# A change to a kernel

A Trainium2 kernel in raw Bass. Each change is traced through the code before it is run; then its result is given, and at the end why.

## The inputs

From the reference program:

~~~python
kernel_name = 'mk_adaln_d1_jaxref_r4_a59ed6'
~~~

The reference program's inputs, by name, type and shape:

~~~text
L0_attn_x: float32 [1, 2048, 1024]
L0_attn_A_log: float32 [1024, 16]
L0_attn_D: float32 [1024]
L0_attn_x_proj_w: float32 [64, 1024]
L0_attn_dt_proj_w: float32 [1024, 32]
L0_attn_dt_proj_b: float32 [1024]
L0_ffn_gate_w: float32 [2752, 1024]
L0_ffn_up_w: float32 [2752, 1024]
L0_ffn_down_w: float32 [1024, 2752]
L0_ffn_gate_a: float32 [16, 1024]
L0_ffn_gate_b: float32 [2752, 16]
L0_ffn_up_a: float32 [16, 1024]
L0_ffn_up_b: float32 [2752, 16]
L0_ffn_down_a: float32 [16, 2752]
L0_ffn_down_b: float32 [1024, 16]
L0_c: float32 [1, 1024]
L0_wmod: float32 [1024, 6144]
~~~

## The kernel

This version passes the check below. Parts that the changes do not touch are left out, as marked.

~~~python
from contextlib import ExitStack
import concourse.bass as bass
from concourse import mybir
ALU = mybir.AluOpType
ACT = mybir.ActivationFunctionType
F32 = mybir.dt.float32
F32R = mybir.dt.float32r
P = 128
D = 1024
ND = D // P
TOKENS = 2048
CH = [256, 320, 368, 368, 368, 368]
CHUNKS = len(CH)
AT = [sum(CH[:c]) for c in range(CHUNKS)]
TM = max(CH)
assert sum(CH) == TOKENS and 2 * CH[0] <= 512
NS = 16
RANK = 32
HID = 2752
NH = -(-HID // P)
LORA = 16
LORA_AT = HID % P
EPS = 1e-5
PAIRS = ND // 2
GROUPS = NS * PAIRS
# ... lines 26 to 28 left out
ROOTS = [(-1.009357380, 1.051701750), (2.321705430, 0.657580490), (0.082258520, 1.804857290), (1.424749690, 1.643818170)]
RS = LOG1P[-1] ** 0.125
FACTORS = [(-RS * re, (RS * im) ** 2) for re, im in ROOTS]
NF = len(FACTORS)
MOD_ORDER = [1, 0, 2, 3, 4, 5]
CA, SA, GA, SB, CB, GB = range(6)
MOD_COLS = 256
MOD_BLOCKS = 6 * D // MOD_COLS
MOD_SLOTS = 5
MOD_LATE = 3
MOD_EACH = D // MOD_COLS
ROW_SLOTS = 2
BY_VECTOR = [0, 3, 5, 8, 10]
BY_GPSIMD = [1, 4, 9]
BY_TENSOR = [2, 6, 7] + list(range(11, MOD_BLOCKS))
LATES = [range(0, 4), range(4, 6), range(6, 7), range(7, 8), range(8, 12)] + [range(b, b + 1) for b in range(12, MOD_BLOCKS)]
GATE_LATE = 4
MOD_HOMES = {5: "y1", 6: "y2", 7: "ring", 8: "hb1"}
def mod_slot(b):
    if b < 8:
        return b
    return 8 if b == 11 else (b - 8) % MOD_LATE if b < 11 else (b - 12) % MOD_LATE
def mod_before(b):
    return ([None] + [x for x in range(b) if mod_slot(x) == mod_slot(b)])[-1]
def mod_nth(b):
    return len([x for x in range(b + 1) if mod_slot(x) == mod_slot(b)])
def mod_next(b):
    return next((x for x in range(b + 1, MOD_BLOCKS) if mod_slot(x) == mod_slot(b)), None)
def late_of(b):
    return [b in late for late in LATES].index(True)
PARTS = [(0, 7), (7, 14), (14, NH)]
PART_MAX = 8
UNITS = [("lora_a", 0, 0)]
# ... lines 62 to 65 left out
NU = len(UNITS)
BOTH = max(u for u, unit in enumerate(UNITS) if unit[0] == "both")
HALF = HID % P
assert 2 * HALF == P
GU_COLS = (ND + 1) * P
TD_COLS = LORA_AT + LORA
SLOT = GU_COLS
W_SLOTS, RAW_SLOTS, BANKS = 4, 2, 4
PREP_SLOTS = W_SLOTS
AHEAD_HI, AHEAD_LO = 3, 2
RING, C_SLOTS = 4, 3
RING_FIRST = 5
C_IN_ROWS = C_SLOTS * TM // CH[0]
BC0, BC1, DA0, DA1 = range(4)
def unit_at(*unit):
    return UNITS.index(unit)
def lo_cols(u):
    kind, part, _ = UNITS[u]
    n = PARTS[part][1] - PARTS[part][0]
    return {"lora_a": ND * P, "gate": GU_COLS, "up": GU_COLS, "both": GU_COLS, "lora_down": n * TD_COLS, "down": n * P}[kind]
def raw_cols(u):
    return min(lo_cols(u), ND * P)
def passes(u):
    kind, part, _ = UNITS[u]
    n = PARTS[part][1] - PARTS[part][0]
    return {"lora_a": 3 * ND, "gate": 3 * ND + 1, "up": 3 * ND + 1, "both": 3 * ND + 1}.get(kind, 3 * n)
LN_ORDER = [(0, 0), (0, 1), (1, 0)] + [x for c in range(1, CHUNKS) for x in ([(0, c + 1)] if c + 1 < CHUNKS else []) + [(1, c)]]
def ln_index(k, c):
    return LN_ORDER.index((k, c))
def group_id(c, n):
    return GROUPS * c + n
def state_of(c, n):
    return divmod(n, PAIRS) if c else (n % NS, n // NS)
def rows_before(c):
    return 0 if c == 0 else GROUPS + NS * (c - 1)
def row_id(c, n):
    return n if c == 0 else rows_before(c) + n // PAIRS
def row_state(k):
    return (0, k % NS) if k < GROUPS else (1 + (k - GROUPS) // NS, (k - GROUPS) % NS)
def c_copies(k):
    return min(k + 1, NS) if k < GROUPS else NS + k - GROUPS + 1
def c_is_kept(k):
    return NS <= k < GROUPS
def last_group_of_row(k):
    if k < GROUPS:
        return k
    c, s = divmod(k - GROUPS, NS)
    return group_id(c + 1, PAIRS * s + PAIRS - 1)
def v_time(n):
    return (n + 151) / 960
LEADS = [7] + [11] * (CHUNKS - 1)
HEAD_AT = {17: [("sum", 0)], 18: [("sum2", 0)], 19: [("cen", 0), ("cen", 1)], 20: [("cen", 2), ("cen", 3)], 21: [("sq", 0)], 22: [("sq2", 0)], 24: [("rstd", 0)],
# ... lines 118 to 120 left out
    for k, kind in enumerate(("dt", "sp", "soft", "u", "keep")):
        HEAD_AT.setdefault(33 + 3 * i + k - (k > 2), []).append((kind, i))
TAIL_AT = {1: [("sum", 0), ("sum2", 0)], 3: [("cen", 0), ("cen", 1)], 4: [("cen", 2), ("cen", 3)], 5: [("sq", 0), ("sq2", 0)], 7: [("rstd", 0)],
           8: [("norm", 0), ("norm", 1), ("aff", 0)], 9: [("aff", 1), ("norm", 2), ("norm", 3)], 10: [("aff", 2), ("aff", 3)]}
TAIL_FIRST = {0: [("sum", 0)], 1: [("sum2", 0)], 2: [("cen", i) for i in range(PAIRS)], 3: [("sq", 0), ("sq2", 0)], 4: [("rstd", 0)],
              5: [("norm", 0), ("norm", 1), ("aff", 0), ("norm", 2), ("norm", 3), ("aff", 1)], 6: [("aff", 2), ("aff", 3)]}
FOLD_FROM = 3
HEAD_FOLDED = {n: [x for x in at if x[0] not in ("sum", "sum2", "cen", "sq", "sq2")] for n, at in HEAD_AT.items()}
# ... lines 129 to 131 left out
def folded(k, c):
    return k == 0 and c >= FOLD_FROM
WHOLE = ("sum", "sum2", "sq", "sq2", "rstd")
def head(c, n):
    out = []
    for kind, i in (HEAD_FOLDED if c >= FOLD_FROM else HEAD_AT).get(n, []):
        if kind in WHOLE:
            out.append((kind, 0, c))
        elif kind in ("cen", "norm", "aff"):
            out.append((kind, 0, c, i))
        elif kind in ("proj", "xs"):
            out.append((kind, c))
        else:
            out.append((kind, c, i))
    return out
def tail(c, n):
    return [(kind, 1, c) if kind in WHOLE else (kind, 1, c, i) for kind, i in (TAIL_AT if c else TAIL_FIRST).get(n, [])]
def weight(p):
    kind = p[0]
    if kind == "grp":
        return 3 * v_time(0) + 5.3 * CH[p[1]] / 960 + 0.3
    if kind in ("cen", "norm"):
# ... lines 154 to 161 left out
def tail_pieces(c):
    out = []
    for n in range(LEADS[c]):
        out += [(("grp", c + 1, n), 0)] if c + 1 < CHUNKS else [((None,), 3)]
        out += [(p, 0) for p in tail(c, n)]
    return out
def period_pieces(c):
    if c + 1 == CHUNKS:
        return []
    out = []
    for n in range(LEADS[c], GROUPS):
        out.append((("grp", c + 1, n), 0))
        if c + 2 < CHUNKS:
            out += [(p, 0) for p in head(c + 2, n)]
    out += tail_pieces(c + 1)
    return [(p, w or weight(p)) for p, w in out]
OTF = [u for u in range(NU) if u % 3 == 1]
PREP = [u for u in range(NU) if u not in OTF]
NPREP = len(PREP)
PREP_BEFORE = 2
PREP_BUFFERS = RAW_SLOTS + MOD_SLOTS - MOD_LATE
def raw_of_prep(i):
    return i % RAW_SLOTS if i < PREP_BEFORE else (i - PREP_BEFORE + RAW_SLOTS) % PREP_BUFFERS
def raw_before(i):
    return ([None] + [x for x in range(i) if raw_of_prep(x) == raw_of_prep(i)])[-1]
def raw_nth(i):
    return len([x for x in range(i + 1) if raw_of_prep(x) == raw_of_prep(i)])
def raw_next(i):
    return next((x for x in range(i + 1, NPREP) if raw_of_prep(x) == raw_of_prep(i)), None)
def first_pieces():
    preps = iter(range(PREP_BEFORE))
    def prep():
        return [("prep", next(preps))]
    def row(b):
        return [("row", b), ("row2", b)]
    def cols(*blocks):
        return [("col", b) for b in blocks]
    def cen(k, c):
        return [("cen", k, c, q) for q in range(PAIRS)]
    out = [("vrow", 0), ("vcopy", 0), ("grow", 1), ("sum", 0, 0), ("sum2", 0, 0)] + cen(0, 0) + row(2) + [("rowc", 2), ("sq", 0, 0), ("sq2", 0, 0)]
    out += [("vrow", 3), ("vcopy", 3), ("grow", 4)] + cols(0, 1, 2, 3) + [("vrow", 5), ("rstd", 0, 0), ("late", 0), ("vcopy", 5), ("consts",)]
    out += [("norm", 0, 0, q) for q in range(PAIRS)] + row(6) + [("rowc", 6)] + cols(4, 5) + [("late", 1), ("aff", 0, 0, 0), ("aff", 0, 0, 1)]
    out += row(7) + [("rowc", 7)] + cols(6) + [("late", 2), ("aff", 0, 0, 2)] + cols(7) + [("late", 3), ("aff", 0, 0, 3), ("dtw",)]
    out += [("vrow", 8), ("vcopy", 8), ("grow", 9), ("proj", 0), ("xs", 0), ("vrow", 10), ("lx", 1), ("dt", 0, 0), ("dt", 0, 1)]
    out += row(11) + [("sp", 0, 0), ("sp", 0, 1), ("vcopy", 10), ("rowc", 11)] + cols(8, 9, 10, 11) + [("soft", 0, 0), ("keep", 0, 0), ("soft", 0, 1), ("keep", 0, 1)]
    out += [("late", 4), ("mod", 1), ("ini", 0, 0), ("u", 0, 0), ("u", 0, 1)] + prep() + [("first",)] + prep()
    a = MOD_EACH
    at = {}
    for i, n in zip(range(2, ND), (0, 3, 6, 9, 12, 15)):
        for k, kind in zip((0, 1, 3, 4), ("dt", "sp", "soft", "keep")):
            at.setdefault(n + k, []).append((kind, 0, i))
        if i % 2 == 0:
            at[n].append(("ini", 0, i // 2))
        at[n + 3].append(("u", 0, i))
    for j, b in enumerate(range(3 * a, 6 * a)):
        for k, kind in enumerate(("row", "row2", "rowc", "col", "late")):
            at.setdefault(5 + 4 * j + max(0, k - (k > 1)), []).append((kind, late_of(b) if kind == "late" else b))
        at.setdefault(j if j < MOD_LATE else 7 + 4 * (j - MOD_LATE), []).append(("lmod", b))
    at.setdefault(5 + 4 * (3 * a), []).append(("mod", 2))
    last, done = 62, PREP_BEFORE
    for n in range(GROUPS):
        out.append(("grp", 0, n))
# ... lines 224 to 238 left out
FIRST = first_pieces()
SCAN_SHARE = 0.985
LAST_LORA = unit_at("lora_down", len(PARTS) - 1, 0)
LATE_PIECES = [LAST_LORA + 1, LAST_LORA + 2]
def pieces_at(c):
    pieces = period_pieces(c)
    total, full = sum(w for _, w in pieces), sum(passes(u) for u in range(NU))
    at, done, u, ended = [[] for _ in range(NU)], 0.0, 0, passes(0)
    for piece, w in pieces:
        while u + 1 < NU and done / total * SCAN_SHARE * full >= ended:
            u += 1
            ended += passes(u)
        if piece[0] is not None:
            at[u].append(piece)
        done += w
    return at
PIECES = [pieces_at(c) for c in range(CHUNKS)]
def bank_plan():
    order = list(FIRST)
    for c in range(CHUNKS):
        for u in range(NU):
            order += [("unit", c, u)] + PIECES[c][u] if u in LATE_PIECES else PIECES[c][u] + [("unit", c, u)]
    place = {item: i for i, item in enumerate(order)}
    held = range(place["first",], place["evac", PAIRS - 1] + 1)
    def free_at(item):
        kind = item[0]
        if kind == "unit":
            g = item[1] * NU + item[2] + (2 if UNITS[item[2]][0] == "gate" or item[2] in (LAST_LORA, LAST_LORA + 1) else 1)
            return place.get(("unit", *divmod(g, NU)), len(order))
        if kind in ("sum", "sq"):
            return place[("cen" if kind == "sum" else "norm", *item[1:], PAIRS - 1)]
        if kind == "proj":
            return place["xs", item[1]]
        if kind == "dt":
            return max(place["u", item[1], item[2]], place["keep", item[1], item[2]])
        if kind == "vrow":
            return place["vcopy", item[1]]
        if kind == "row":
            return place["rowc", item[1]]
        return place["mod", 1] if late_of(item[1]) == GATE_LATE else place["late", late_of(item[1])]
    bank, before, last = {}, {}, [None] * BANKS
    for i, item in enumerate(order):
        if item[0] not in ("unit", "sum", "sq", "proj", "dt", "vrow", "row", "col"):
            continue
        if item[0] == "col" and item[1] > LATES[late_of(item[1])][0]:
            continue
        end = free_at(item)
        free = [b for b in range(BANKS) if (last[b] is None or free_at(last[b]) < i) and not (b == 0 and (i in held or end in held))]
        assert free, item
        b = min(free, key=lambda b: -1 if last[b] is None else free_at(last[b]))
        bank[item], before[item], last[b] = b, last[b], item
    return bank, before
BANK, BEFORE = bank_plan()
def build(nc, x_t, mod_w, cT, ident, x_proj, dt_proj, dt_bias, a_log, d_vec, w_la, w_gu, w_td, w_dn, out_t):
    w_dram = nc.dram_tensor("w_scratch", (NU, P, 2, SLOT), F32, kind="Internal").ap()
    with ExitStack() as ctx:
        def sb(name, shape, dt=F32, to=ctx):
            return to.enter_context(nc.sbuf_tensor(name, shape, dt))
        def sem(name):
            return ctx.enter_context(nc.semaphore(name))
        y = sb("y", [P, 3, ND, TM])
        hb = sb("hb", [P, 2, ND, TM])
# ... lines 301 to 303 left out
        xs = sb("xs", [P, 2, TM], F32R)
# ... lines 305 to 316 left out
        sel = sb("sel", [P, 64], F32R)
# ... lines 318 to 335 left out
        FP = ctx.enter_context(nc.psum_tensor("FP", [P, BANKS, 512], F32))
        SC = ctx.enter_context(nc.psum_tensor("SC", [P, 4, 512], F32))
# ... lines 338 to 349 left out
        pe_b, pe_c, pe_y, pe_unit = sem("b_ready"), sem("c_ready"), sem("y_summed"), sem("unit_done")
# ... lines 351 to 353 left out
        a_ini, a_keep = sem("h_times_d_ready"), sem("dt_kept")
        a_da = [sem(f"decay{a}_ready") for a in range(2)]
        a_bc, a_save = sem("c_copied"), sem("state_kept")
# ... lines 357 to 362 left out
        v_xs, v_soft, v_add, v_u = sem("xs_split"), sem("factor_used"), sem("dt_ready"), sem("u_ready")
        v_dbx, v_ev = sem("dbx_ready"), sem("y_evacuated")
# ... lines 365 to 369 left out
        N_CONST = 4 * 16
        dtw = dtb[:, 1, :, :].rearrange("p k t -> p (k t)")[:, 0:D]
        def pair(t, q, T):
            return t[:, 2 * q:2 * q + 2, 0:T]
        def pair_of(t, c, q):
            return t[:, c % 2, 2 * q:2 * q + 2, 0:CH[c]]
        def tile_of(t, c, i):
            return t[:, c % 2, i, 0:CH[c]]
        def bank_of(*item):
            return FP[:, BANK[item], 0:CH[item[2] if item[0] in ("sum", "sq") else item[1]]]
        def bank_free(engine, *item):
            user = BEFORE[item]
            if user is None:
                return
            kind = user[0]
            if kind == "unit":
                engine.wait_ge(v_used, user[1] * NU + user[2] + 1)
            elif kind == "sum":
                engine.wait_ge(v_cen, PAIRS * (ln_index(user[1], user[2]) + 1))
            elif kind == "sq":
                engine.wait_ge(v_norm, PAIRS * (ln_index(user[1], user[2]) + 1))
            elif kind == "proj":
                engine.wait_ge(v_xs, user[1] + 1)
            elif kind == "dt":
                engine.wait_ge(a_keep, ND * user[1] + user[2] + 1)
                engine.wait_ge(v_u, ND * user[1] + user[2] + 1)
            elif kind == "vrow":
                engine.wait_ge(a_acc, BY_VECTOR.index(user[1]) + 1)
            elif kind == "row":
                engine.wait_ge(a_row, BY_TENSOR.index(user[1]) + 1)
            else:
                engine.wait_ge(v_late, late_of(user[1]) + 1)
        def group_after(c, n):
            if n + 1 < GROUPS:
                return c, n + 1
            return (c + 1, 0) if c + 1 < CHUNKS else None
        def loads_until(g):
            return len([k for k in range(g % W_SLOTS, g + 1, W_SLOTS) if k not in OTF])
        def preps_stored(engine):
            for s in range(PREP_SLOTS):
                engine.wait_ge(d_kept[s], 16 * len(range(s, NPREP, PREP_SLOTS)))
        def ypair(c, q):
            return y[:, c % 3, 2 * q:2 * q + 2, 0:CH[c]]
        def over_pair(bank):
            return bank.unsqueeze(1).to_broadcast([P, 2, bank.shape[1]])
        def modc(which, i):
            return mod[:, which, i:i + 1]
        def prep_ready(engine, i):
            engine.wait_ge(g_prep, i + 1)
        def preps_done(engine):
            engine.wait_ge(g_prep, NPREP)
        def prep_raw(i):
            s = raw_of_prep(i)
            if s < RAW_SLOTS:
                return raw[:, s, :]
            return modw[:, MOD_LATE + s - RAW_SLOTS, :, :].rearrange("p k t -> p (k t)")[:, 0:SLOT]
        def mod_block(b):
            home = MOD_HOMES.get(mod_slot(b))
            if home is None:
                return modw[:, mod_slot(b), :, :]
            whole = {"y1": y[:, 1, :, :].rearrange("p k t -> p (k t)"), "y2": y[:, 2, :, :].rearrange("p k t -> p (k t)"),
                     "ring": ring[:, :, :, :].rearrange("p r a t -> p (r a t)"), "hb1": hb[:, 1, :, :].rearrange("p k t -> p (k t)")}[home]
            return whole[:, 0:ND * MOD_COLS].rearrange("p (k t) -> p k t", k=ND)
        def mod_used(engine, b):
            if b in BY_VECTOR:
                engine.wait_ge(v_acc, ND * (BY_VECTOR.index(b) + 1))
            elif b in BY_GPSIMD:
                engine.wait_ge(g_acc, 4 * (BY_GPSIMD.index(b) + 1))
            else:
                engine.wait_ge(pe_row, BY_TENSOR.index(b) + 1)
        def decays(c, n, a):
            if c == 0:
                return SC[:, DA0 + n % 2, a * CH[0]:(a + 1) * CH[0]]
            return SC[:, DA0 + a, 0:CH[c]]
        def c_of(k):
            c, _ = row_state(k)
            if c == 0:
                s = k % NS
                if s < C_IN_ROWS:
                    return c_row[:, :, :].rearrange("p s t -> p (s t)")[:, s * CH[0]:(s + 1) * CH[0]]
                if s == C_IN_ROWS:
                    return tda[:, 0:CH[0]]
                at = (s - C_IN_ROWS - 1) * CH[0]
                return y[:, 2, :, :].rearrange("p k t -> p (k t)")[:, at:at + CH[0]]
            return c_row[:, (k - GROUPS) % C_SLOTS, 0:CH[c]]
        def y_summed(engine, c):
            if c == 0:
                engine.wait_ge(v_ev, PAIRS)
            else:
                engine.wait_ge(g_add, GROUPS * c)
        def ring_of(c, n):
            if c == 0:
                at = n % RING_FIRST * 2 * CH[0]
                return ring[:, :, :, :].rearrange("p r a t -> p (r a t)")[:, at:at + 2 * CH[0]].rearrange("p (a t) -> p a t", a=2)
            return ring[:, n % RING, :, 0:CH[c]]
        def ring_free(engine, c, n):
            if c == 0 and n >= RING_FIRST:
                engine.wait_ge(pe_y, n - RING_FIRST + 1)
            elif c == 1 and n < RING:
                engine.wait_ge(pe_y, min(GROUPS, GROUPS - 2 + n))
            elif c:
                engine.wait_ge(g_add, group_id(c, n) - RING - GROUPS + 1)
        def unit_weights(u):
            kind, part, j = UNITS[u]
            k0, k1 = PARTS[part]
            return {"lora_a": lambda: w_la, "gate": lambda: w_gu[j, 0], "up": lambda: w_gu[j, 1], "both": lambda: w_gu[j, 0],
                    "lora_down": lambda: w_td[:, k0:k1, :], "down": lambda: w_dn[j, :, k0:k1, :]}[kind]()
        def shaped(dst, src):
            return dst if len(src.shape) == 2 else dst.rearrange("p (k m) -> p k m", k=src.shape[1])
# ... lines 479 to 481 left out
            def load_mod(b):
                if mod_before(b) is not None:
                    mod_used(sp, mod_before(b))
                sp.dma_start(mod_block(b), mod_w[b]).then_inc(d_mod[mod_slot(b)], 16)
            def load_prep(i):
                u = PREP[i]
                if raw_before(i) is not None:
                    prep_ready(sp, raw_before(i))
                elif raw_of_prep(i) >= RAW_SLOTS:
                    mod_used(sp, MOD_LATE + raw_of_prep(i) - RAW_SLOTS)
                src = unit_weights(u)
                sp.dma_start(shaped(prep_raw(i)[:, 0:lo_cols(u)], src), src).then_inc(d_prep[raw_of_prep(i)], 16)
            def store_prep(i):
                w = lo_cols(PREP[i])
                prep_ready(sp, i)
                sp.dma_start(w_dram[PREP[i], :, :, 0:w], wts[:, i % PREP_SLOTS, :, 0:w].bitcast(F32)).then_inc(d_kept[i % PREP_SLOTS], 16)
            def store_otf(u):
                w = lo_cols(u)
                sp.wait_ge(g_lo, OTF.index(u) + 1)
                sp.dma_start(w_dram[u, :, :, 0:w], wts[:, u % W_SLOTS, :, 0:w].bitcast(F32)).then_inc(d_kept_late, 16)
            def load_x(c):
                if c >= 3:
                    sp.wait_ge(d_out[c % 3], 16 * ND * (c // 3))
                elif c == 2:
                    sp.wait_ge(g_hc, GROUPS)
                elif c == 1:
                    mod_used(sp, 5)
                sp.dma_start(y[:, c % 3, :, 0:CH[c]], x_t[:, :, AT[c]:AT[c] + CH[c]]).then_inc(d_x[c % 3], 16)
            def load_raw(k):
                u = OTF[k]
                src = unit_weights(u)
                if k >= RAW_SLOTS:
                    sp.wait_ge(g_lo, k - RAW_SLOTS + 1)
                elif k == 0:
                    preps_done(sp)
                sp.dma_start(shaped(raw[:, k % RAW_SLOTS, 0:lo_cols(u)], src), src).then_inc(d_raw[k % RAW_SLOTS], 16)
# ... lines 518 to 531 left out
            def store_out(c, m):
                sp.wait_ge(v_used, c * NU + unit_at("down", len(PARTS) - 1, m) + 1)
                sp.dma_start(out_t[:, m, AT[c]:AT[c] + CH[c]], y[:, c % 3, m, 0:CH[c]]).then_inc(d_out[c % 3], 16)
# ... lines 535 to 582 left out
        def _(pe):
            mm = nc.tensor.matmul
            def mod_row(b):
                pe.wait_ge(d_mod[mod_slot(b)], 16 * mod_nth(b))
                bank_free(pe, "row", b)
                for k in range(ND // 2):
                    mm(FP[0:1, BANK["row", b], 0:MOD_COLS], vec[:, 3, k:k + 1], mod_block(b)[:, k, :], start=(k == 0), stop=False)
            def mod_row_rest(b):
                for k in range(ND // 2, ND):
                    last = mm(FP[0:1, BANK["row", b], 0:MOD_COLS], vec[:, 3, k:k + 1], mod_block(b)[:, k, :], start=False, stop=(k == ND - 1))
                last.then_inc(pe_row, 1)
# ... lines 594 to 613 left out
            def tile_sum(bank, of, T, tiles, count=ND):
                for i in tiles:
                    last = mm(bank, ones[:, :], of[:, i, 0:T], start=(i == 0), stop=(i == count - 1))
                return last
            def sum_split(k, c):
                return ND - 2 if (k, c) == (1, 0) else ND // 2
            def c_bcast(k):
                if c_is_kept(k):
                    return
                c, s = row_state(k)
                at = RANK + NS + s
                pe.wait_ge(v_xs, c + 1)
                if k >= 2:
                    pe.wait_ge(v_dbx, last_group_of_row(k - 2) + 1)
                mm(SC[:, BC0 + k % 2, 0:CH[c]], sel[:, at:at + 1].to_broadcast([P, P]), xs[:, c % 2, 0:CH[c]], start=True, stop=True).then_inc(pe_c, 1)
            def b_bcast(k):
                c, s = row_state(k)
                at = RANK + s
                if c_is_kept(k):
                    pe.wait_ge(v_dbx, last_group_of_row(k - 2) + 1)
                else:
                    pe.wait_ge(a_bc, c_copies(k))
                mm(SC[:, BC0 + k % 2, 0:CH[c]], sel[:, at:at + 1].to_broadcast([P, P]), xs[:, c % 2, 0:CH[c]], start=True, stop=True).then_inc(pe_b, 1)
            def add_states(n):
                q, s = divmod(n, NS)
                T = CH[0]
                pe.wait_ge(g_hc, n + 1)
                if s == 0 and q:
                    pe.wait_ge(v_ev, q)
                elif n == 0:
                    pe.wait_ge(a_keep, ND // PAIRS)
                    pe.wait_ge(v_late, GATE_LATE + 1)
                mm(FP[:, 0, 0:2 * T].rearrange("p (a t) -> p a t", a=2), eye[:, 64:], ring_of(0, n),
                   start=(s == 0), stop=(s == NS - 1)).then_inc(pe_y, 1)
            def piece(p):
# ... lines 649 to 655 left out
                elif kind == "sum":
# ... lines 657 to 664 left out
                    if folded(k, c):
                        pe.wait_ge(g_fold, 4 * (c - FOLD_FROM) + 2)
                        tile_sum(bank_of(*p), hb[:, c % 2, :, :], CH[c], range(ND // 2), ND // 2).then_inc(pe_sum, 1)
                        return
                    tile_sum(bank_of(*p), y[:, c % 3, :, :], CH[c], range(sum_split(k, c)))
# ... lines 670 to 698 left out
                elif kind == "dt":
                    _, c, i = p
                    T = CH[c]
# ... lines 702 to 707 left out
                    mm(bank_of(*p), dhi[:, at], xs[:, c % 2, 0:T], start=True, stop=False)
                    mm(bank_of(*p), dlo[:, at], xs[:, c % 2, 0:T], start=False, stop=True).then_inc(pe_dt, 1)
                elif kind == "first":
                    pe.wait_ge(a_const, 4)
# ... lines 712 to 733 left out
            def products(out, pairs, start=True, stop=True):
                n = len(pairs)
                for k, ((w_hi, w_lo), (x_hi, x_lo)) in enumerate(pairs):
                    for e, (w, x) in enumerate(((w_hi, x_hi), (w_hi, x_lo), (w_lo, x_hi))):
                        last = mm(out, w, x, start=(start and k == 0 and e == 0), stop=(stop and k == n - 1 and e == 2))
                return last
# ... lines 740 to 796 left out
        def _(act):
            A = nc.scalar.activation
# ... lines 799 to 814 left out
                        act.wait_ge(v_scan[a], g)
                    A(decays(c, n, a), tile_of(dtb, c, i), ACT.Exp, scale=aneg[:, i * NS + s:i * NS + s + 1]).then_inc(a_da[a], 1)
            def copy_c(k):
                if c_is_kept(k):
                    return
                act.wait_ge(pe_c, c_copies(k))
                if k >= GROUPS + C_SLOTS:
                    act.wait_ge(g_hc, last_group_of_row(k - C_SLOTS) + 1)
                elif k >= GROUPS:
                    act.wait_ge(g_hc, GROUPS - NS + C_IN_ROWS)
                if k < NS and k > C_IN_ROWS:
                    mod_used(act, 6)
                A(c_of(k), SC[:, BC0 + k % 2, 0:CH[row_state(k)[0]]], ACT.Copy).then_inc(a_bc, 1)
            def keep_state(c, n):
                T = CH[c]
                s, q = state_of(c, n)
                for a in range(2):
                    act.wait_ge(v_scan[a], group_id(c, n) + 1)
                A(hst[:, s * ND + 2 * q:s * ND + 2 * q + 2], ring_of(c, n)[:, :, T - 1], ACT.Copy).then_inc(a_save, 1)
            def hi_part(u, hi, src):
                w = raw_cols(u)
                last = A(hi[:, 0:w], src[:, 0:w], ACT.Copy)
                if UNITS[u][0] in ("gate", "up", "both"):
                    last = A(hi[64:128, w:], src[64:128, w:], ACT.Copy)
                return last
            def prep_hi(i):
                act.wait_ge(d_prep[raw_of_prep(i)], 16 * raw_nth(i))
                if i >= PREP_SLOTS:
                    act.wait_ge(d_kept[i % PREP_SLOTS], 16 * (i // PREP_SLOTS))
                hi_part(PREP[i], wts[:, i % PREP_SLOTS, 0, :], prep_raw(i)).then_inc(a_prep, 1)
            def piece(p):
                kind = p[0]
                if kind == "consts":
                    act.wait_ge(d_const, N_CONST)
                    A(aneg[:, :], aneg[:, :], ACT.Exp).then_inc(a_const, 1)
                    act.wait_ge(a_const, 2)
                    A(aneg[:, :], aneg[:, :], ACT.Copy, scale=-1.0).then_inc(a_const, 1)
                    A(sel[:, :], eye[:, 0:64], ACT.Copy).then_inc(a_const, 1)
                elif kind == "dtw":
                    act.wait_ge(d_dtw, 16)
                    A(dhi[:, :], dtw, ACT.Copy).then_inc(a_const, 1)
                elif kind == "rowc":
                    b, i = p[1], BY_TENSOR.index(p[1])
                    act.wait_ge(pe_row, i + 1)
                    if i >= ROW_SLOTS:
                        act.wait_ge(pe_col, BY_TENSOR[i - ROW_SLOTS] + 1)
                    A(mrow[0:1, i % ROW_SLOTS, :], FP[0:1, BANK["row", b], 0:MOD_COLS], ACT.Copy).then_inc(a_row, 1)
                elif kind == "vcopy":
                    b, i = p[1], BY_VECTOR.index(p[1])
                    act.wait_ge(v_acc, ND * (i + 1))
                    if i >= 2:
                        act.wait_ge(pe_col, BY_VECTOR[i - 2] + 1)
                    A(macc[:, i % 2, :], FP[:, BANK["vrow", b], 0:MOD_COLS], ACT.Copy).then_inc(a_acc, 1)
                elif kind == "prep":
                    prep_hi(p[1])
                elif kind == "cen":
                    _, k, c, q = p
                    act.wait_ge(v_cen, PAIRS * ln_index(k, c) + q + 1)
                    if k == 0 and c >= 2:
                        act.wait_ge(pe_sq, ln_index(1, c - 2) + 1)
                    A(pair_of(dtb, c, q), pair_of(hb, c, q), ACT.Square).then_inc(a_sq, 1)
                elif kind == "rstd":
                    _, k, c = p
# ... lines 878 to 901 left out
                elif kind == "ini":
# ... lines 903 to 906 left out
                    if c:
                        act.wait_ge(v_add, ND * c)
                    if c + q:
                        act.wait_ge(g_ini, PAIRS * c + q)
# ... lines 911 to 913 left out
                elif kind == "xs":
                    c = p[1]
                    act.wait_ge(pe_xp, c + 1)
                    if c >= 2:
                        act.wait_ge(pe_c, c_copies(rows_before(c - 1) - 1))
                        act.wait_ge(pe_b, rows_before(c - 1))
                        act.wait_ge(pe_dt, ND * (c - 1))
                    A(xs[:, c % 2, 0:CH[c]], bank_of("proj", c), ACT.Copy).then_inc(a_xs, 1)
                elif kind == "sp":
                    _, c, i = p
# ... lines 924 to 932 left out
                    A(e, e, ACT.Exp, scale=-1.0).then_inc(a_sp, 1)
                    act.wait_ge(a_sp, t + 1)
                    A(bank, e, ACT.Square, scale=RS, bias=consts[:, 1:2]).then_inc(a_fac, 1)
                    if c and i == 0:
                        act.wait_ge(g_ini, PAIRS * (c + 1))
                    for f in range(1, NF):
                        if t:
                            act.wait_ge(v_soft, NF * (t - 1) + f + 1)
                        A(sqb[:, f - 1, 0:T], e, ACT.Square, scale=RS, bias=consts[:, 1 + f:2 + f]).then_inc(a_fac, 1)
                elif kind == "keep":
                    _, c, i = p
                    t = ND * c + i
                    act.wait_ge(v_add, t + 1)
                    A(tile_of(dtb, c, i), bank_of("dt", c, i), ACT.Copy).then_inc(a_keep, 1)
                elif kind == "first":
                    copy_c(0)
                    act.wait_ge(a_const, 3)
                    decay(0, 0)
                    copy_c(1)
                    decay(0, 1)
                    copy_c(2)
                elif kind == "grp":
                    _, c, n = p
                    if c == 0:
                        keep_state(0, n)
# ... lines 958 to 971 left out
            def split_hi(g):
                k = OTF.index(g)
                act.wait_ge(d_raw[k % RAW_SLOTS], 16 * (k // RAW_SLOTS + 1))
                if g >= W_SLOTS:
                    act.wait_ge(pe_unit, g - W_SLOTS + 1)
                else:
                    preps_stored(act)
                hi_part(g, wts[:, g % W_SLOTS, 0, :], raw[:, k % RAW_SLOTS, :]).then_inc(a_hi, 1)
            def before(c, u):
                kind, part, j = UNITS[u]
                g, T = c * NU + u, CH[c]
                if kind == "lora_a":
                    act.wait_ge(pe_unit, g + 1)
                    A(ts[:, 0:T], FP[:, BANK["unit", c, u], 0:T], ACT.Copy).then_inc(a_ts, 1)
                elif kind == "gate":
                    act.wait_ge(pe_unit, g + 1)
                    if c * NH + j >= 2:
                        act.wait_ge(g_hlo, c * NH + j - 1)
                    A(hid[:, j % 2, 0:T], FP[:, BANK["unit", c, u], 0:T], ACT.Tanh, scale=0.5).then_inc(a_th, 1)
                elif kind == "both":
                    act.wait_ge(pe_unit, g + 1)
                    act.wait_ge(g_hlo, c * NH + j - 1)
                    A(hid[0:HALF, j % 2, 0:T], FP[0:HALF, BANK["unit", c, u], 0:T], ACT.Tanh, scale=0.5).then_inc(a_th, 1)
                    A(tda[0:HALF, 0:T], FP[HALF:P, BANK["unit", c, u], 0:T], ACT.Copy).then_inc(a_up, 1)
            def after(c, u):
                kind, part, j = UNITS[u]
                g, T = c * NU + u, CH[c]
                if kind == "up":
                    act.wait_ge(v_used, g + 1)
                    A(hhi[:, j % PART_MAX, 0:T], hid[:, j % 2, 0:T], ACT.Copy).then_inc(a_hh, 1)
                elif kind == "both":
                    act.wait_ge(v_used, g + 1)
                    A(hhi[0:HALF, j % PART_MAX, 0:T], hid[0:HALF, j % 2, 0:T], ACT.Copy).then_inc(a_hh, 1)
                elif kind == "lora_down" and part == len(PARTS) - 1:
                    act.wait_ge(v_used, g + 1)
                    at = slice(LORA_AT, LORA_AT + LORA)
                    A(hhi[at, (NH - 1) % PART_MAX, 0:T], hid[at, NH % 2, 0:T], ACT.Copy).then_inc(a_hh, 1)
            act.wait_ge(d_c, 16)
            act.wait_ge(v_const, 1)
# ... lines 1011 to 1033 left out
        def _(dve):
            V = nc.vector
            def dbx(c, n):
                T = CH[c]
                s, q = state_of(c, n)
                k = row_id(c, n)
                if c == 0 and s == 0:
                    dve.wait_ge(v_u, 2 * q + 2)
                elif c and n == 0:
                    dve.wait_ge(v_u, ND * (c + 1))
                dve.wait_ge(pe_b, k + 1)
                if c == 0 and n == 0:
                    mod_used(dve, 7)
                ring_free(dve, c, n)
                V.tensor_tensor(ring_of(c, n), pair_of(hb, c, q), over_pair(SC[:, BC0 + k % 2, 0:T]), ALU.mult).then_inc(v_dbx, 1)
            def mod_vectors(n):
                step = [{1: 0, 2: 3}[n]]
                at = BANK["col", LATES[GATE_LATE][0]]
                def scratch():
                    return FP[:, at, ND:2 * ND] if n == 1 else small[:, 1, :]
                def then(ins):
                    step[0] += 1
                    ins.then_inc(v_modstep, 1)
                    dve.wait_ge(v_modstep, step[0])
                def signed(v):
                    then(V.tensor_scalar(small[:, 0, :], v, 0.0, 2.0, ALU.is_ge, ALU.mult))
                    then(V.scalar_tensor_tensor(out=scratch(), in0=small[:, 0, :], scalar=-1.0, in1=v, op0=ALU.add, op1=ALU.mult))
                    then(V.tensor_scalar(scratch(), scratch(), 0.25, None, ALU.max))
                    return dict(in0=small[:, 0, :], scalar=-1.0, in1=scratch(), op0=ALU.add, op1=ALU.mult)
                if n == 1:
                    dve.wait_ge(pe_col, LATES[GATE_LATE][-1] + 1)
                    V.scalar_tensor_tensor(out=mod[:, GA, :], **signed(FP[:, at, 0:ND])).then_inc(v_late, 1)
                    dve.wait_ge(v_late, GATE_LATE + 1)
                    V.tensor_tensor(gad[:, :], mod[:, GA, :], vec[:, 1, :], ALU.mult).then_inc(v_mod, 1)
                else:
                    dve.wait_ge(v_late, len(LATES))
                    then(V.tensor_scalar(mod[:, CB, :], mod[:, CB, :], 1.0, None, ALU.add))
                    V.scalar_tensor_tensor(out=mod[:, GB, :], **signed(mod[:, GB, :])).then_inc(v_mod, 1)
                dve.wait_ge(v_mod, n)
            def piece(p, between=()):
# ... lines 1074 to 1076 left out
                elif kind == "vrow":
# ... lines 1078 to 1080 left out
                    dve.wait_ge(d_mod[mod_slot(b)], 16 * mod_nth(b))
                    V.tensor_scalar(acc, mod_block(b)[:, 0, :], vec[:, 3, 0:1], None, ALU.mult).then_inc(v_acc, 1)
                    for k in range(1, ND):
                        dve.wait_ge(v_acc, ND * i + k)
                        V.scalar_tensor_tensor(out=acc, in0=mod_block(b)[:, k, :], scalar=vec[:, 3, k:k + 1], in1=acc,
                                               op0=ALU.mult, op1=ALU.add).then_inc(v_acc, 1)
                elif kind == "late":
                    blocks = LATES[p[1]]
# ... lines 1089 to 1093 left out
                    if p[1] == 0:
                        V.tensor_scalar(mod[:, CA, :], FP[:, BANK["col", 0], 0:w], 1.0, None, ALU.add).then_inc(v_late, 1)
                    else:
                        V.tensor_copy(mod[:, n, at:at + w], FP[:, BANK["col", blocks[0]], 0:w]).then_inc(v_late, 1)
                elif kind == "cen":
                    _, k, c, q = p
# ... lines 1100 to 1105 left out
                    V.scalar_tensor_tensor(out=pair_of(hb, c, q), in0=over_pair(bank_of("sum", k, c)), scalar=-1.0 / D,
                                           in1=ypair(c, q), op0=ALU.mult, op1=ALU.add).then_inc(v_cen, 1)
                elif kind == "rstd":
                    _, k, c = p
                    li = ln_index(k, c)
                    bank, row = bank_of("sq", k, c), seed[:, 0:CH[c]]
                    dve.wait_ge(a_rs, li + 1)
                    V.tensor_scalar(bank, bank, 1.0 / D, EPS, ALU.mult, ALU.add).then_inc(v_step, 1)
                    dve.wait_ge(v_step, 4 * li + 1)
                    V.scalar_tensor_tensor(out=bank, in0=bank, scalar=-0.5, in1=row, op0=ALU.mult, op1=ALU.mult).then_inc(v_step, 1)
                    dve.wait_ge(v_step, 4 * li + 2)
                    V.tensor_tensor(bank, bank, row, ALU.mult).then_inc(v_step, 1)
                    dve.wait_ge(v_step, 4 * li + 3)
                    V.scalar_tensor_tensor(out=bank, in0=bank, scalar=1.5, in1=row, op0=ALU.add, op1=ALU.mult).then_inc(v_step, 1)
                    dve.wait_ge(v_step, 4 * li + 4)
                elif kind == "norm":
                    _, k, c, q = p
                    V.tensor_tensor(pair_of(hb, c, q), pair_of(hb, c, q), over_pair(bank_of("sq", k, c)), ALU.mult).then_inc(v_norm, 1)
                elif kind == "xs":
                    c = p[1]
                    T = CH[c]
                    dve.wait_ge(a_xs, c + 1)
                    V.tensor_tensor(xs[64:128, c % 2, 0:T], FP[64:128, BANK["proj", c], 0:T], xs[64:128, c % 2, 0:T].bitcast(F32), ALU.subtract).then_inc(v_xs, 1)
                elif kind == "soft":
                    _, c, i = p
# ... lines 1131 to 1150 left out
                elif kind == "grp":
                    _, c, n = p
                    T = CH[c]
# ... lines 1154 to 1215 left out
            def lora_low(c):
                T = CH[c]
                dve.wait_ge(a_hh, (c + 1) * (NH + 1))
                at, k = slice(LORA_AT, LORA_AT + LORA), (NH - 1) % PART_MAX
                V.tensor_tensor(hlo[at, k, 0:T], hid[at, NH % 2, 0:T], hhi[at, k, 0:T].bitcast(F32), ALU.subtract).then_inc(v_hlo, 1)
# ... lines 1221 to 1257 left out
        def _(pool):
            G = nc.gpsimd
            def add(c, n):
                q = n % PAIRS
                pool.wait_ge(g_hc, group_id(c, n) + 1)
                if n < PAIRS:
                    pool.wait_ge(g_ini, PAIRS * c + q + 1)
                else:
                    pool.wait_ge(g_add, GROUPS * (c - 1) + n - PAIRS + 1)
                G.tensor_tensor(ypair(c, q), ypair(c, q), ring_of(c, n), ALU.add).then_inc(g_add, 1)
# ... lines 1268 to 1321 left out
            def lo_in_pass(u):
                s, w, k = u % W_SLOTS, lo_cols(u), OTF.index(u)
                pool.wait_ge(a_hi, k + 1)
                G.tensor_tensor(wts[:, s, 1, 0:w], raw[:, k % RAW_SLOTS, 0:w], wts[:, s, 0, 0:w].bitcast(F32), ALU.subtract).then_inc(g_lo, 1)
            def after(c, u):
                kind, part, j = UNITS[u]
                T = CH[c]
                if kind in ("up", "both"):
                    rows = slice(0, P if kind == "up" else HALF)
                    pool.wait_ge(a_hh, c * (NH + 1) + j + 1)
                    k = j % PART_MAX
                    G.tensor_tensor(hlo[rows, k, 0:T], hid[rows, j % 2, 0:T], hhi[rows, k, 0:T].bitcast(F32), ALU.subtract).then_inc(g_hlo, 1)
# ... lines 1334 to 1351 left out
    def columns(v):
        return v.reshape(ND, P).T
    def blocks(w, rows):
        padded = np.zeros((rows, w.shape[1]), w.dtype)
        padded[:w.shape[0]] = w
        return padded.reshape(rows, w.shape[1] // P, P).transpose(2, 1, 0)
# ... lines 1358 to 1369 left out
        b_rows = padded.reshape(NH, P, LORA).transpose(0, 2, 1)
# ... lines 1371 to 1388 left out
def kernel(**inputs):
    import numpy as np
    import concourse.bacc as bacc
    from concourse.bass_utils import run_bass_kernel_spmd
    nc = bacc.Bacc("TRN2", target_bir_lowering=False, num_devices=1, dynamic_dma_scratch_size=4096)
    arrays = {n: np.ascontiguousarray(a) for n, a in layout(**{k: np.asarray(v) for k, v in inputs.items()}).items()}
    args = {n: nc.dram_tensor(n, a.shape, F32, kind="ExternalInput").ap() for n, a in arrays.items()}
    out_t = nc.dram_tensor("out_t", (P, ND, TOKENS), F32, kind="ExternalOutput").ap()
    build(nc, **args, out_t=out_t)
    r = run_bass_kernel_spmd(nc, [arrays], core_ids=[0])
    return np.ascontiguousarray(r.results[0]["out_t"].transpose(2, 1, 0)).reshape(1, TOKENS, D)
~~~

## The check

Each version is built for the chip and then run in the instruction-level simulator with its race detector on. The run must end, and the outputs must be finite and agree with the reference within bounds. A version can fail by a data race, a semaphore race, a deadlock, NaN or inf, wrong values, a read of memory that it has not written, or a refusal by the build. The simulator fills memory that was never written with NaN and refuses most reads of bytes that still belong to an earlier tile.

## Change 1, to the kernel above

~~~diff
--- before.py
+++ after.py
@@ -77,6 +77,7 @@
 RING_FIRST = 5
 C_IN_ROWS = C_SLOTS * TM // CH[0]
 BC0, BC1, DA0, DA1 = range(4)
+B_BANK = BANKS - 1
 def unit_at(*unit):
     return UNITS.index(unit)
 def lo_cols(u):
@@ -208,7 +209,7 @@
     a = MOD_EACH
     at = {}
     for i, n in zip(range(2, ND), (0, 3, 6, 9, 12, 15)):
-        for k, kind in zip((0, 1, 3, 4), ("dt", "sp", "soft", "keep")):
+        for k, kind in zip((0, 1, 2, 3), ("dt", "sp", "soft", "keep")):
             at.setdefault(n + k, []).append((kind, 0, i))
         if i % 2 == 0:
             at[n].append(("ini", 0, i // 2))
@@ -260,8 +261,11 @@
             order += [("unit", c, u)] + PIECES[c][u] if u in LATE_PIECES else PIECES[c][u] + [("unit", c, u)]
     place = {item: i for i, item in enumerate(order)}
     held = range(place["first",], place["evac", PAIRS - 1] + 1)
+    b_rows = range(place["first",], place["grp", 0, GROUPS - 1] + 1)
     def free_at(item):
         kind = item[0]
+        if kind == "first":
+            return b_rows.stop - 1
         if kind == "unit":
             g = item[1] * NU + item[2] + (2 if UNITS[item[2]][0] == "gate" or item[2] in (LAST_LORA, LAST_LORA + 1) else 1)
             return place.get(("unit", *divmod(g, NU)), len(order))
@@ -278,12 +282,17 @@
         return place["mod", 1] if late_of(item[1]) == GATE_LATE else place["late", late_of(item[1])]
     bank, before, last = {}, {}, [None] * BANKS
     for i, item in enumerate(order):
+        if item[0] == "first":
+            assert last[B_BANK] is None or free_at(last[B_BANK]) < i
+            bank[item], before[item], last[B_BANK] = B_BANK, last[B_BANK], item
+            continue
         if item[0] not in ("unit", "sum", "sq", "proj", "dt", "vrow", "row", "col"):
             continue
         if item[0] == "col" and item[1] > LATES[late_of(item[1])][0]:
             continue
         end = free_at(item)
-        free = [b for b in range(BANKS) if (last[b] is None or free_at(last[b]) < i) and not (b == 0 and (i in held or end in held))]
+        free = [b for b in range(BANKS) if (last[b] is None or free_at(last[b]) < i) and not (b == 0 and (i in held or end in held))
+                and not (b == B_BANK and (i in b_rows or end in b_rows))]
         assert free, item
         b = min(free, key=lambda b: -1 if last[b] is None else free_at(last[b]))
         bank[item], before[item], last[b] = b, last[b], item
@@ -384,6 +393,8 @@
             kind = user[0]
             if kind == "unit":
                 engine.wait_ge(v_used, user[1] * NU + user[2] + 1)
+            elif kind == "first":
+                engine.wait_ge(v_dbx, GROUPS)
             elif kind == "sum":
                 engine.wait_ge(v_cen, PAIRS * (ln_index(user[1], user[2]) + 1))
             elif kind == "sq":
@@ -399,6 +410,10 @@
                 engine.wait_ge(a_row, BY_TENSOR.index(user[1]) + 1)
             else:
                 engine.wait_ge(v_late, late_of(user[1]) + 1)
+        def row_bank(k):
+            if k < GROUPS and k % 3 == 0:
+                return FP[:, B_BANK, 0:CH[0]]
+            return SC[:, BC0 + ((k - 1) % 3 if k < GROUPS else k % 2), 0:CH[row_state(k)[0]]]
         def group_after(c, n):
             if n + 1 < GROUPS:
                 return c, n + 1
@@ -623,17 +638,21 @@
                 c, s = row_state(k)
                 at = RANK + NS + s
                 pe.wait_ge(v_xs, c + 1)
-                if k >= 2:
+                if k == 0:
+                    bank_free(pe, "first")
+                elif 3 <= k < GROUPS:
+                    pe.wait_ge(v_dbx, k - 2)
+                elif k >= GROUPS:
                     pe.wait_ge(v_dbx, last_group_of_row(k - 2) + 1)
-                mm(SC[:, BC0 + k % 2, 0:CH[c]], sel[:, at:at + 1].to_broadcast([P, P]), xs[:, c % 2, 0:CH[c]], start=True, stop=True).then_inc(pe_c, 1)
+                mm(row_bank(k), sel[:, at:at + 1].to_broadcast([P, P]), xs[:, c % 2, 0:CH[c]], start=True, stop=True).then_inc(pe_c, 1)
             def b_bcast(k):
                 c, s = row_state(k)
                 at = RANK + s
                 if c_is_kept(k):
-                    pe.wait_ge(v_dbx, last_group_of_row(k - 2) + 1)
+                    pe.wait_ge(v_dbx, k - 2)
                 else:
                     pe.wait_ge(a_bc, c_copies(k))
-                mm(SC[:, BC0 + k % 2, 0:CH[c]], sel[:, at:at + 1].to_broadcast([P, P]), xs[:, c % 2, 0:CH[c]], start=True, stop=True).then_inc(pe_b, 1)
+                mm(row_bank(k), sel[:, at:at + 1].to_broadcast([P, P]), xs[:, c % 2, 0:CH[c]], start=True, stop=True).then_inc(pe_b, 1)
             def add_states(n):
                 q, s = divmod(n, NS)
                 T = CH[0]
@@ -824,7 +843,7 @@
                     act.wait_ge(g_hc, GROUPS - NS + C_IN_ROWS)
                 if k < NS and k > C_IN_ROWS:
                     mod_used(act, 6)
-                A(c_of(k), SC[:, BC0 + k % 2, 0:CH[row_state(k)[0]]], ACT.Copy).then_inc(a_bc, 1)
+                A(c_of(k), row_bank(k), ACT.Copy).then_inc(a_bc, 1)
             def keep_state(c, n):
                 T = CH[c]
                 s, q = state_of(c, n)
@@ -1045,7 +1064,7 @@
                 if c == 0 and n == 0:
                     mod_used(dve, 7)
                 ring_free(dve, c, n)
-                V.tensor_tensor(ring_of(c, n), pair_of(hb, c, q), over_pair(SC[:, BC0 + k % 2, 0:T]), ALU.mult).then_inc(v_dbx, 1)
+                V.tensor_tensor(ring_of(c, n), pair_of(hb, c, q), over_pair(row_bank(k)), ALU.mult).then_inc(v_dbx, 1)
             def mod_vectors(n):
                 step = [{1: 0, 2: 3}[n]]
                 at = BANK["col", LATES[GATE_LATE][0]]
~~~

### Trace

1. The diff, hunk by hunk.
- `B_BANK = BANKS - 1` = 3, a bank of `FP`.
- `first_pieces`: chunk 0's soft and keep move from n+3 and n+4 to n+2 and n+3.
- `bank_plan`: range `b_rows`, a `free_at` case for "first", an assignment of bank 3 to "first", and a filter on bank 3.
- `bank_free`: user "first" waits `v_dbx` ≥ GROUPS.
- `row_bank(k)`: three places for rows below 64, two after.
- `c_bcast` and `b_bcast`: new waits and place.
- `copy_c` and `dbx`: they read `row_bank(k)`.

2. Constants. ND = 8, PAIRS = 4, GROUPS = 64. Chunk 0 has one row per group, k = n, for k = 0..63. `c_is_kept` holds for 16..63. `row_bank` gives 0→FP3, 1→BC0, 2→BC1, 3→FP3, 4→BC0; 61→BC0, 62→BC1, 63→FP3; 64→BC0, 65→BC1. A row is 256 fp32, 1 KiB of a 2 KiB bank. All shapes are [128, 256] in chunk 0 and [128, CH[c]] later, so `over_pair` sees the same shape as before.

3. Could a C broadcast overwrite a live B row? For k = 3, `pe.wait_ge(v_dbx, k - 2)` waits for 1, so group 0, the FP3 reader, is done. For k = 15 it waits for 13, so groups 0..12 are done, row 12 among them. Rows 1 and 2 meet fresh SC banks. For a kept row, k = 16 waits for 14 (row 13 read); k = 40 waits for 38 (row 37 read); k = 63 waits for 61 (row 60 read). The reuse distance is three everywhere, and each wait names that row's reader.

4. Could B overwrite C before the copy, or the copy read the wrong bank? In chunk 0, k < 16: `c_bcast` increments `pe_c`; `copy_c` waits `c_copies(k)` = k+1 and reads `row_bank(k)`; `b_bcast` waits `a_bc` ≥ k+1. C and B of one k share one bank in sequence. DVE then waits `pe_b` ≥ k+1 and reads that place. Writer, copier, second writer and reader all call `row_bank` with the same k, so no stale name remains among the printed users.

5. The seam at 64. `c_bcast(64)` waits `v_dbx` ≥ last_group_of_row(62)+1 = 63. Its bank BC0 was last read by group 61, which is covered. `c_bcast(65)` waits for 64, and BC1's last reader was group 62, also covered. Row 66 waits for row 64's last group: 64 belongs to chunk 1, s = 0, whose last group is 64+3 = 67, so the wait is 68. The two-place alternation resumes correctly.

6. Who owns FP bank 3 around "first"? Before it, `assert last[B_BANK] is None or free_at(last[B_BANK]) < i` demands that the old user is finished in the order, and `c_bcast(0)` calls `bank_free(pe, "first")`, waiting on that user's semaphore. During `b_rows` the filter excludes bank 3 for any item starting or ending there. An item starting before and ending after the whole range would slip past the filter, but the assert would catch it. Afterwards the next user finds BEFORE equal to ("first",) and waits `v_dbx` ≥ 64; group 63 is the last FP3 reader in chunk 0. In `bank_free` the "first" branch does not use `user[1]`, so the one-element tuple is safe.

7. Accumulation bits. The Trainium skill's PSUM page states that a matmul with the first flag clears the written bits over its whole bank and quadrants. The broadcasts are single matmuls with start and stop. Bank 0 keeps the state sums alone and bank 3 holds no open group in the period, so no other group's bits are cleared.

8. Does the moved soft/keep order break? For i = 2: dt at 0, sp at 1, soft at 2, keep then u at 3. For i = 3, dt is appended to `at[3]` after those two. For i = 7: dt 15, sp 16, soft 17, keep and u 18. `at[n + 3].append` finds the key, since keep created it. ACT's keep waits `v_add` ≥ t+1, and the soft of the same tile precedes it in the order. `dbx` at n = 16 needs `v_u` ≥ 4; u for tiles 2 and 3 stands at 3 and 6, well ahead.

9. Is a cycle possible? Waits on `v_dbx` for chunk 0 are loosened by one row. The added wait at `c_bcast(0)` is for an earlier user in the common order. dt of tile i+1 can now reuse the bank of tile i at the same n; it waits for keep and u of tile i, both earlier in the order. The exact pipelining inside PE's and DVE's "grp" lines is left out; the printed changes add no wait on a later item.

10. Are two banks, 1 and 2, enough inside `b_rows` while bank 0 is held? dt now takes one at a time (step 8; formerly tiles overlapped for one group). For late blocks, row takes 5+4j to 6+4j and col 7+4j to 8+4j, also one at a time. So dt plus row/col fit exactly two. For n = 15: keep and u of tile 6 precede dt of tile 7, with col 14 beside it: two.

11. The tight point is chunk 1's layer norm. `HEAD_AT` puts sum at 17 and its last cen at 20. If the loop emits `head(1, n)` unshifted, n = 17 has dt of tile 7 (until 18), the row of block 15 (j = 3) and that sum: three items for two banks, and `assert free, item` would refuse. The lines of the loop that place chunk 1's head are left out, so neither the shift nor the order is known, and this stays a risk rather than a finding. From 33 on, dt at 33+3i lives until its keep at +3, placed before the next dt, with row/col beside it: two banks suffice.

12. Space and legality. No SBUF is added. FP32 PSUM writes by PE and reads by ACT and DVE are legal; DVE's `dbx` takes one PSUM input and one SBUF input.

13. Weighing. No printed line yields a race, wrong bank or cycle. The riskiest new access is the row 63 read of FP bank 3 before later users, closed by `engine.wait_ge(v_dbx, GROUPS)`. The remaining risk is a build refusal from the bank plan around n = 17, resting on unseen lines. The forecast is a pass, with that reservation.

Verdict before the run: it passes the check (chance of passing: 64 in 100).

### Result

The version failed with a data race.

~~~text
PsumBankConflict: PSUM bank conflict (core 0): Activation READ(FP) and the earlier DVE READ(FP) both use PSUM bank 2, partitions 0-31, and nothing orders them: the earlier instruction is DVE instruction #106 and engine Activation is only synchronized with DVE instructions through #105.
Prior Instruction I-19552 : DVE TensorScalarPtr wait:S[h_times_d_ready]>=2 out=[dt.float32@hb_set+736:[[5888, 128], [1, 256]]] in=[dt.float32@FP_set+1024:[[2048, 128], [1, 256]], dt.float32@mod_set+18:[[48, 128], [1, 1]], dt.float32@hb_set+736:[[5888, 128], [1, 256]]] op0=AluOpType.mult reverse0=False op1=AluOpType.mult reverse1=False apply_transpose=False is_tensor_scalar_addr=False is_scalar_tensor_tensor=True is_tensor_tensor_scan=False negate_second_output=False  update:S[u_ready]++1
Current Instruction I-14090 : ACT Activation wait:S[dt_ready]>=3 out=[dt.float32@dtb_set+736:[[5888, 128], [1, 256]]] in=[dt.float32@FP_set+1024:[[2048, 128], [1, 256]], 0, 1, 0] func=ActivationFunctionType.Copy  update:S[dt_kept]++1
~~~

## Why change 1 failed

Another version passed the same check. Against the failing version:

~~~diff
--- before.py
+++ after.py
@@ -961,7 +961,7 @@
                 elif kind == "keep":
                     _, c, i = p
                     t = ND * c + i
-                    act.wait_ge(v_add, t + 1)
+                    act.wait_ge(v_add if c == 0 and i < 2 else v_u, t + 1)
                     A(tile_of(dtb, c, i), bank_of("dt", c, i), ACT.Copy).then_inc(a_keep, 1)
                 elif kind == "first":
                     copy_c(0)
~~~

The message names the pair. DVE's `u` for tile 2 (`hb_set+736`, 736 = 2 × 368) and ACT's `keep` for tile 2 both read `FP_set+1024`, bank 2 of 512-float banks.

The `keep` piece waits only `v_add` ≥ 3. The `u` waits `h_times_d_ready` ≥ 2, raised by `ini`, which ACT issues before this `keep`. Neither waits for the other. The changed tuple `(0, 1, 2, 3)` puts `keep` in the list at n + 3, the list that also receives `u`.

Before, `keep` stood at n + 4. What ordered it is likely `keep_state(0, n)`, which waits for that group's scans in `v_scan[a]`. With `keep` at n + 4 those scans likely follow `u` on DVE; at n + 3 they likely precede it. The message agrees: ACT is synchronized with DVE through #105, and `u` is #106.

The repair's `act.wait_ge(v_add if c == 0 and i < 2 else v_u, t + 1)` makes `keep` follow that `u`, a cure. Tiles 0 and 1 keep `v_add`, because their `keep` precedes the `ini` that `u` likely needs.

A chip can be harmed. The Trainium skill's PSUM page measures ScalarE and VectorE reads of one bank and quadrant as a collision with wrong data, if the two overlap; that overlap here is not run.

The trace in hindsight. Step 8 went wrong. It wrote "keep then u at 3" and of `keep` checked only that "ACT's keep waits `v_add` ≥ t+1" and that the tile's soft comes before it, treating the piece order as harmless. It never asked whether two engines' reads of one dt bank need an order between them. The printed code showed both users: `free_at` returns `max(place["u", ...], place["keep", ...])` and `bank_free` waits on both `a_keep` and `v_u`. The printed `keep` waits on `v_add` alone, so only the one-group distance from `u` to `keep` stood between them, and the hunk removed it. The PSUM page counts reads against reads as collisions.

Step 13's "No printed line yields a race" falls with it. Step 11's doubt about a build refusal did not come true: the failing version reached the simulator. The `row_bank` checks in steps 2 to 7 agree with the printed lines, and the passing version leaves those lines unchanged.

To carry over. When a change moves a piece in a schedule shared by several engines, list every engine that touches its PSUM bank, reads included, and find the semaphore that orders each pair. If only distance in the schedule ordered them, recheck it after the move.
